# A change to a kernel

A Trainium2 kernel in Tile for eight cores. Each change is traced through the code before it is run; then its result is given, and at the end why.

## The inputs

From the reference program:

~~~python
kernel_name = 'mk_hybrid_d1_jaxref_r8_6f90a3'
~~~

The reference program's inputs, by name, type and shape, before any split over the cores:

~~~text
L0_attn_a_x: bfloat16 [4, 1024, 128]
L0_attn_a_w_attn: bfloat16 [256, 128]
L0_attn_a_b_attn: bfloat16 [256]
L0_attn_a_w_k2: bfloat16 [128, 128]
L0_attn_a_b_k2: bfloat16 [128]
L0_attn_a_w_proj: bfloat16 [128, 128]
L0_attn_a_b_proj: bfloat16 [128]
L0_attn_b_W_in: bfloat16 [128, 512]
L0_attn_b_conv_w: bfloat16 [256, 1, 4]
L0_attn_b_conv_b: bfloat16 [256]
L0_attn_b_W_x: bfloat16 [256, 96]
L0_attn_b_W_dt: bfloat16 [64, 256]
L0_attn_b_b_dt: bfloat16 [256]
L0_attn_b_A_log: bfloat16 [256, 16]
L0_attn_b_D: bfloat16 [256]
L0_attn_b_W_out: bfloat16 [256, 128]
L0_ffn_sw1: bfloat16 [128, 256]
L0_ffn_sw2: bfloat16 [128, 256]
L0_ffn_sw3: bfloat16 [256, 128]
L0_ffn_ew1: bfloat16 [8, 128, 256]
L0_ffn_ew2: bfloat16 [8, 128, 256]
L0_ffn_ew3: bfloat16 [8, 256, 128]
L0_ffn_rw: bfloat16 [128, 8]
L0_ffn_rb: bfloat16 [8]
~~~

## The kernel

This version passes the check below. Parts that the changes do not touch are left out, as marked.

~~~python
import contextlib
import numpy as np
from concourse import mybir, bass
from concourse.libnrt import PhysicalAddress
from concourse.kernels.custom_comms.operand import DstId, remote_transfer
from concourse.kernels.custom_comms.subchip_allgather import plan
A = mybir.ActivationFunctionType
O = mybir.AluOpType
BF, HF, F32, U32 = mybir.dt.bfloat16, mybir.dt.float16, mybir.dt.float32, mybir.dt.uint32
T, D = 1024, 128
LS = [256, 512, 256]
NCH = len(LS)
ST = [sum(LS[:c]) for c in range(NCH)]
SC = 8.0 ** -0.5
def input_shard_spec():
    return {
        "L0_attn_a_x": (("core_a", "core_b"), None, None),
        "L0_attn_a_w_k2": ("hbm", None),
        "L0_attn_a_b_k2": ("hbm",),
        "L0_attn_b_W_dt": (None, "hbm"),
        "L0_attn_b_b_dt": ("hbm",),
        "L0_attn_b_A_log": ("hbm", None),
        "L0_attn_b_D": ("hbm",),
    }
class K:
    pass
def kernel(tc, ins, outs):
    nc = tc.nc
    V, S, G, PE = nc.vector, nc.scalar, nc.gpsimd, nc.tensor
    i_ = lambda n: ins["L0_" + n]
    k = K()
    with contextlib.ExitStack() as st:
        P = st.enter_context(tc.sbuf_pool(name="sb", bufs=1))
        PS = st.enter_context(tc.psum_pool(name="ps", bufs=1))
        DR = st.enter_context(tc.tile_pool(name="dr", bufs=1, space=bass.MemoryType.DRAM))
        def sb(name, shape, dt=HF, bufs=1):
            return P.tile(shape, dt, tag=name, name=name, bufs=bufs)
        def pt_(tag, bufs, shape=None, dt=F32):
            return PS.tile(shape or [128, 512], dt, tag=tag, name=tag, bufs=bufs)
        def pv():
            return pt_("pv", 1)
        def ab(dt=F32):
            return pt_("ab", 6, [128, 512] if dt == F32 else [128, 1024], dt)
        def acc():
            return pt_("acc", 1)
        def exp_table():
            if k.table != "exp":
                S.preload_act_table_set("natural_log_exp_and_others")
                k.table = "exp"
        def silu_table():
            if k.table != "silu":
                S.preload_act_table_set("silu_and_others")
                k.table = "silu"
# ... lines 54 to 61 left out
        def send(slot, src_of, dst_of):
            for arm in tc.SwitchCoreId([mybir.EngineType.Pool], n=128):
                me = plan(2, 0)[arm.pa.phys]
                tr = []
                for d, w in enumerate(me.writes):
                    pa = PhysicalAddress.from_phys(w.dst)
                    tr.append(remote_transfer(
                        dst_ids=[DstId(rid=pa.rid, pnc=pa.pnc)], dma_engine_mask=w.engines,
                        remote_sem=cc.sems[slot].sem, src=src_of(d), dst=dst_of(me.rank)))
                cc.remote_dma_fused(tr)
# ... lines 72 to 81 left out
        blk = (ii[:, None] // 32 == ii[None] // 32) & (ii[:, None] % 32 < 8) & (ii[None] % 32 < 8)
# ... lines 83 to 188 left out
        G.memset(nhalf[:], -0.5)
        def rstd(mv, ve, n, act=False):
            if act:
                exp_table()
                S.activation(ve[:, 0:n], mv[:, 0:n, 1], A.Ln, bias=epsc[:])
                S.activation(ve[:, 0:n], ve[:, 0:n], A.Exp, scale=-0.5)
                return
            V.tensor_scalar(ve[:, 0:n], mv[:, 0:n, 1], 1e-5, None, op0=O.add)
            G.tensor_tensor(ve[:, 0:n], ve[:, 0:n], nhalf[:, 0:n], op=O.pow)
        wpad = sb("wpad", [128, 3, 256], BF)
        selb = sb("selb", [64, 256], BF)
        def weights():
            V.tensor_copy(selb[:], sel)
            k.wps = ab(), ab()
            for m in range(3):
                PE.matmul(k.wps[m // 2][:, (m % 2) * 256:(m % 2) * 256 + 256], lhsT=wnat[:, m, :], rhs=selb[:], start=True, stop=True)
        def weights2():
            V.tensor_copy(wpad[:, 0:2, :].rearrange("p a b -> p (a b)"), k.wps[0][:])
            S.copy(wpad[:, 2, :], k.wps[1][:, 0:256])
        bcol = sb("bcol", [128, 2, 3], F32)
        bt = sb("bt", [128, 2], F32)
        def biases():
            ps = ab()
            for g in range(2):
                PE.matmul(ps[:, 3 * g:3 * g + 3], lhsT=selb[:, g * 128:(g + 1) * 128], rhs=bnat[:], start=(g == 0), stop=(g == 1))
            V.tensor_copy(bcol[:], ps[:, 0:6].rearrange("p (g m) -> p g m", g=2))
            V.tensor_scalar(bcol[:, :, 1], bcol[:, :, 1], row8, None, op0=O.add)
            V.tensor_scalar(bt[:], bcol[:, :, 2], 0.01 * SC, None, op0=O.mult)
        sq = sb("sq", [64, 2, D], F32)
        nr_ = sb("nr_", [64, 2], F32)
        half = sb("half", [64, 2], F32)
        G.memset(half[:], 0.5)
        def bound1():
            V.tensor_tensor(sq[:], wnat[:, 0:2, :], wnat[:, 0:2, :], op=O.mult)
            V.tensor_reduce(nr_[:], sq[:], axis=mybir.AxisListType.X, op=O.add)
            G.tensor_tensor(nr_[:], nr_[:], half[:], op=O.pow)
        def bound2():
            ba_ = sb("ba_", [64, 2], F32)
            pr_ = sb("pr_", [64, 1], F32)
            V.scalar_tensor_tensor(ba_[:], bnat[:, 0:2], -1.0, bnat[:, 0:2], op0=O.mult, op1=O.max)
            V.scalar_tensor_tensor(nr_[:], nr_[:], 11.32, ba_[:], op0=O.mult, op1=O.add)
            V.tensor_tensor(pr_[:], nr_[:, 0:1], nr_[:, 1:2], op=O.mult)
            k.pr = pr_
        def bound3():
            pr_ = k.pr
            mb = sb("mb", [1, 1], F32)
            fl = sb("fl", [1, 1], mybir.dt.int32)
            ps = ab()
            PE.matmul(ps[0:1, 0:8], lhsT=pr_[:], rhs=headsel, start=True, stop=True)
            V.tensor_reduce(mb[:], ps[0:1, 0:8], axis=mybir.AxisListType.X, op=O.max)
            V.tensor_scalar(fl[:], mb[:], 60.0 / SC, None, op0=O.is_gt)
            k.fl = fl
        def flag():
            k.flag = nc.values_load(k.fl[0:1, 0:1], engines=(mybir.EngineType.PE, mybir.EngineType.DVE), min_val=0, max_val=1)
        def true_max(cs):
            with tc.If(k.flag > 0):
                nm = sb("nm", [128, 8, 32], HF)
                mrow = sb("mrow", [128, 8, 2], F32)
                V.memset(nm[:], 0.0)
                for t in range(ST[cs[0]] // 128, (ST[cs[-1]] + LS[cs[-1]]) // 128):
                    ts = slice(t * 128, t * 128 + 128)
                    w = (t + 1) * 128
                    for h in range(8):
                        g, j = h // 4, h % 4
                        rows = slice(32 * j, 32 * j + 8)
                        for i, o in enumerate(range(0, w, 512)):
                            n = min(512, w - o)
                            ps = ab()
                            PE.matmul(ps[:, 0:n], lhsT=qT[rows, g, ts], rhs=kT[rows, g, o:o + n], start=True, stop=True, tile_position=(32 * j, 0))
                            if o + n == w:
                                V.scalar_tensor_tensor(ps[:, n - 128:n], strict, -1e30, ps[:, n - 128:n], op0=O.mult, op1=O.add)
                            V.tensor_reduce(mrow[:, h, i:i + 1], ps[:, 0:n], axis=mybir.AxisListType.X, op=O.max)
                    V.tensor_reduce(mrow[:, :, 0], mrow[:, :, 0:(w + 511) // 512], axis=mybir.AxisListType.X, op=O.max)
                    V.tensor_scalar(nm[:, :, 8], mrow[:, :, 0], -1.0, None, op0=O.mult)
                    pt = ab(HF)
                    for g in range(2):
                        PE.transpose(pt[:, g * 128:(g + 1) * 128], nm[:, 4 * g:4 * g + 4, :].rearrange("p j i -> p (j i)"), idh)
                    V.tensor_tensor(qT[:, :, ts], qT[:, :, ts], pt[:, 0:256].rearrange("p (g t) -> p g t", g=2), op=O.add)
        xn = sb("xn", [128, 8, D])
        xnT = sb("xnT", [128, T + 1])
        qT = sb("qT", [128, 2, T])
        kT = sb("kT", [128, 2, T])
        qaT = sb("qaT", [128, 2, T])
        kaT = sb("kaT", [128, 2, T])
        katok = sb("katok", [128, 8, 256])
        vsh = sb("vsh", [128, 8, 64])
        k.S = None
        xst = sb("xst", [128, 8, 6], F32)
        xmv = sb("xmv", [128, 8, 2], F32)
        xve = sb("xve", [128, 8], F32)
        def xstats(lo, hi):
            a, b = lo // 128, hi // 128
            for t in range(a, b):
                V.bn_stats(xst[:, t, :], xt[:, t, :])
            for t in range(a, b):
                V.bn_aggr(xmv[:, t, :], xst[:, t, :])
        def xrstd(lo, hi):
            a, b = lo // 128, hi // 128
            rstd(xmv[:, a:b], xve[:, a:b], b - a)
        def xapply(lo, hi):
            a, n = lo // 128, (hi - lo) // 128
            ps = ab(HF)
            for t in range(a, a + n):
                V.tensor_scalar(xn[:, t, :], xt[:, t, :], xmv[:, t, 0:1], xve[:, t:t + 1], op0=O.subtract, op1=O.mult)
            for t in range(n):
                PE.transpose(ps[:, t * 128:(t + 1) * 128], xn[:, a + t, :], idh)
            V.tensor_copy(xnT[:, lo:hi], ps[:, 0:hi - lo])
        def qk(lo, hi):
            w = hi - lo
            for g in range(2):
                gs = slice(g * 128, g * 128 + 128)
                p1 = ab()
                PE.matmul(p1[:, 0:w], lhsT=wpad[:, 0, gs], rhs=xnT[:, lo:hi], start=True, stop=True)
                V.tensor_scalar(qT[:, g, lo:hi], p1[:, 0:w], bcol[:, g, 0:1], None, op0=O.add)
                p1 = ab()
                PE.matmul(p1[:, 0:w], lhsT=wpad[:, 1, gs], rhs=xnT[:, lo:hi], start=True, stop=True)
                S.activation(kT[:, g, lo:hi], p1[:, 0:w], A.Identity, bias=bcol[:, g, 1:2])
        def vproj(lo, hi):
            ps = ab()
            a, n = lo // 128, (hi - lo) // 128
            for t in range(n):
                PE.matmul(ps[:, t * 64:(t + 1) * 64], lhsT=xnT[:, lo + t * 128:lo + t * 128 + 128], rhs=vsel[:], start=(t == 0), stop=(t == n - 1))
            V.tensor_copy(vaug[:, a:a + n, :, 0:8], ps[:, 0:n * 64].rearrange("p (t h i) -> p t h i", t=n, h=8))
        def qaka(lo, hi):
            w = hi - lo
            for g in range(2):
                gs = slice(g * 128, g * 128 + 128)
                V.scalar_tensor_tensor(qaT[:, g, lo:hi], qT[:, g, lo:hi], 0.02, qT[:, g, lo:hi], op0=O.mult, op1=O.min)
                p2 = ab()
                PE.matmul(p2[:, 0:w], lhsT=wpad[:, 2, gs], rhs=xnT[:, lo:hi], start=True, stop=True)
                S.activation(kaT[:, g, lo:hi], p2[:, 0:w], A.Tanh, bias=bt[:, g:g + 1], scale=0.01 * SC)
                V.tensor_scalar(kaT[:, g, lo:hi], kaT[:, g, lo:hi], 0.5 * SC, 0.5 * SC, op0=O.mult, op1=O.add)
        def vshift(ts):
            ps = ab()
            for t in ts:
                o = t * 128 + 1
                PE.matmul(ps[:, (t - ts[0]) * 64:(t - ts[0] + 1) * 64], lhsT=xnT[:, o:o + 128], rhs=vsel[:], start=(t == ts[0]), stop=(t == ts[-1]))
            n = len(ts)
            V.tensor_copy(vsh[:, ts[0]:ts[0] + n, :], ps[:, 0:n * 64].rearrange("p (t f) -> p t f", t=n))
        def katoks(lo, hi):
            a, n = lo // 128, (hi - lo) // 128
            for g in range(2):
                ps = ab(HF)
                for t in range(n):
                    PE.transpose(ps[:, t * 128:(t + 1) * 128], kaT[:, g, lo + t * 128:lo + t * 128 + 128], idh)
                V.tensor_copy(katok[:, a:a + n, g * 128:(g + 1) * 128], ps[:, 0:n * 128].rearrange("p (t f) -> p t f", t=n))
        class Attn:
            def __init__(self, c):
                self.c, self.kb0, self.L, self.s0 = c, ST[c] // 128, LS[c], ST[c]
                kb0 = self.kb0
                if LS[c] == 512:
                    packs = [[(kb, 0)] for kb in range(kb0)] + [[(kb0, 0)], [(kb0 + 1, 1), (kb0 + 3, 3)], [(kb0 + 2, 2)]]
                else:
                    packs = [[(kb, 0), (kb + 1, 0)] for kb in range(0, kb0, 2)] + [[(kb0, 0), (kb0 + 1, 1)]]
                self.work = [(g, pk) for g in range(2) for pk in packs]
                self.i = 0
                self.pend = []
                self.y = [None, None]
                self.late = []
            def score(self):
                c, L, s0 = self.c, self.L, self.s0
                g, pk = self.work[self.i]
                self.i += 1
                off, segs = 0, []
                for kb, dq in pk:
                    segs.append((kb, dq, off, L - 128 * dq))
                    off += L - 128 * dq
                pts = [sb("pt", [128, 2, 512], BF, 4) for _ in range(2)]
                s_ = [ab() for _ in range(4)]
                for kb, dq, o, w in segs:
                    for j in range(4):
                        rows = slice(32 * j, 32 * j + 32)
                        PE.matmul(s_[j][:, o:o + w], lhsT=kT[rows, g, kb * 128:kb * 128 + 128],
                                  rhs=qT[rows, g, s0 + 128 * dq:s0 + L], start=True, stop=True, tile_position=(32 * j, 0))
                for j in range(4):
                    S.activation(pts[j // 2][:, j % 2, 0:off], s_[j][:, 0:off], A.Exp, scale=SC)
                for pt in pts:
                    for kb, dq, o, w in segs:
                        if kb >= self.kb0:
                            G.affine_select(out=pt[:, :, o:o + 128], in_=pt[:, :, o:o + 128], pattern=[[0, 2], [1, 128]],
                                            compare_op=O.is_ge, fill=0.0, base=0, channel_multiplier=-1)
                self.pend.append((g, pts, segs))
            def pvmm(self):
                g, pts, segs = self.pend.pop(0)
                first = self.y[g] is None
                if first:
                    self.y[g] = pv()
                last = self.kb0 + 2 if self.L == 512 else self.kb0 + 1
                for kb, dq, o, w in segs:
                    for j in range(4):
                        PE.matmul(self.y[g][32 * j:32 * j + 32, 128 * dq:self.L], lhsT=vaug[:, kb, 4 * g + j, :], rhs=pts[j // 2][:, j % 2, o:o + w],
                                  start=first, stop=(kb == last), tile_position=(0, 32 * j))
                    first = False
                if segs[-1][0] == last:
                    self.finish(g)
            def fin(self):
                while self.late:
                    self.late.pop(0)()
            def step(self, n=1):
                if k.table == "silu":
                    exp_table()
                for _ in range(n):
                    if self.i < len(self.work):
                        self.score()
                        self.fin()
                        if len(self.pend) > 1:
                            self.pvmm()
                    elif self.pend:
                        self.fin()
                        self.pvmm()
                    else:
                        self.fin()
            def gen(self):
                while self.i < len(self.work) or self.pend or self.late:
                    self.step(1)
                    yield
            def finish(self, g):
                kb0, L, n = self.kb0, self.L, self.L // 128
                ysb = sb("ysb", [128, 512], F32, 2)
                V.tensor_copy(ysb[:, 0:L], self.y[g][:, 0:L])
                ytp = ab()
                for t in range(n):
                    PE.transpose(ytp[:, t * 128:(t + 1) * 128], ysb[:, t * 128:(t + 1) * 128], idf)
                self.late.append(lambda: self.finish2(g, ytp))
            def finish2(self, g, ytp):
                kb0, L, n = self.kb0, self.L, self.L // 128
                rec = sb("rec", [128, 4, 4], F32, 2)
                yt4 = ytp[:, 0:L].rearrange("p (t j i) -> p t j i", t=n, j=4)
                V.reciprocal(rec[:, 0:n], yt4[:, :, :, 8])
                tsl = slice(kb0, kb0 + n)
                V.tensor_tensor(yar[:, tsl, 4 * g:4 * g + 4, 0:8], yt4[:, :, :, 0:8], rec[:, 0:n].unsqueeze(3).to_broadcast([128, n, 4, 8]), op=O.mult)
                V.tensor_tensor(eau[:, tsl, 4 * g:4 * g + 4, 0:8], vsh[:, tsl].rearrange("p t (h i) -> p t h i", h=8)[:, :, 4 * g:4 * g + 4],
                                yar[:, tsl, 4 * g:4 * g + 4, 0:8], op=O.subtract)
        def ma_gen(c):
            LO = LS[c] // 2
            ysend = sb(f"ysend{c}", [128, 2, 2, LO], HF, 1)
            mas = {}
            def scores(tp, jp):
                if jp == 0:
                    mas[tp] = sb("w4", [128, 4, 512], HF, 4)[:].rearrange("p j (a q) -> p j a q", q=128)
                s_ = ab(), ab()
                for tt in range(2):
                    t = ST[c] // 128 + 2 * tp + tt
                    ts = slice(t * 128, t * 128 + 128)
                    for g in range(2):
                        for jj in range(2):
                            rows = slice(32 * (2 * jp + jj), 32 * (2 * jp + jj) + 8)
                            PE.matmul(s_[jj][:, tt * 256 + g * 128:tt * 256 + g * 128 + 128], lhsT=kaT[rows, g, ts], rhs=qaT[rows, g, ts],
                                      start=True, stop=True, tile_position=(rows.start, 0))
                for jj in range(2):
                    V.tensor_tensor(mas[tp][:, 2 * jp + jj], s_[jj][:].rearrange("p (a q) -> p a q", q=128),
                                    strict.unsqueeze(1).to_broadcast([128, 4, 128]), op=O.mult)
            for tp in range(LS[c] // 256):
                scores(tp, 0)
                yield
                scores(tp, 1)
                yield
                yT = acc()
                ma = mas[tp]
                for tt in range(2):
                    t = ST[c] // 128 + 2 * tp + tt
                    ts = slice(t * 128, t * 128 + 128)
                    sn = None
                    if t < 7:
                        sp = ab()
                        for g in range(2):
                            so = sp[:, g * 128:g * 128 + 128]
                            PE.matmul(so, lhsT=katok[:, t, g * 128:g * 128 + 128], rhs=eau[:, t, 4 * g:4 * g + 4, :].rearrange("p j i -> p (j i)"), start=(g == 0), stop=(g == 1 and k.S is None))
                            if k.S is not None:
                                PE.matmul(so, lhsT=idh, rhs=k.S[:, g, :], start=False, stop=(g == 1))
                        sn = sb("Sst", [128, 2, 128], HF, 3)
                        V.tensor_tensor(sn[:], sp[:, 0:256].rearrange("p (g f) -> p g f", g=2), blockm.unsqueeze(1).to_broadcast([128, 2, 128]), op=O.mult)
                    for g in range(2):
                        yo = yT[:, g * 256 + tt * 128:g * 256 + tt * 128 + 128]
                        PE.matmul(yo, lhsT=yar[:, t, 4 * g:4 * g + 4, :].rearrange("p j i -> p (j i)"), rhs=idh, start=(tt == 0 and g == 0), stop=False)
                        for j in range(4):
                            PE.matmul(yo[32 * j:32 * j + 32], lhsT=eau[:, t, 4 * g + j, :], rhs=ma[:, j, tt * 2 + g, :], start=False, stop=(tt == 1 and g == 1 and t == 0), tile_position=(0, 32 * j))
                    if k.S is not None:
                        for g in range(2):
                            yo = yT[:, g * 256 + tt * 128:g * 256 + tt * 128 + 128]
                            PE.matmul(yo, lhsT=k.S[:, g, :], rhs=qaT[:, g, ts], start=False, stop=(tt == 1 and g == 1))
                    if sn is not None:
                        k.S = sn
                    yield
                if LO == 128:
                    V.tensor_copy(ysend[:].rearrange("p h g t -> p g h t"), yT[:].rearrange("p (g h t) -> p g h t", g=2, h=2))
                else:
                    V.tensor_copy(ysend[:, tp], yT[:].rearrange("p (g t) -> p g t", g=2))
                yield
            send(c, lambda d: ysend[:, d], lambda s: yfull[c][:, s])
        x1, x2, x3 = [[sb(f"x{i}_{c}", [128, LS[c] // 256, D], F32) for c in range(NCH)] for i in (1, 2, 3)]
        x4 = [sb(f"x4_{c}", [128, LS[c] // 256, D], BF) for c in range(NCH)]
# ... lines 481 to 483 left out
        def proj(c):
            n = LS[c] // 256
            cc.wait_inc(cc.sems[c], 16, acquire=[yfull[c][:]], expected_ns=2500)
            ps = ab()
            for t in range(n):
                o = ps[:, t * 128:(t + 1) * 128]
                PE.matmul(o, lhsT=ones[:, 0:128], rhs=bprh[:], start=(t == 0), stop=False)
                for s in range(2):
                    for g in range(2):
                        PE.matmul(o, lhsT=yfull[c][:, s, g, t * 128:(t + 1) * 128], rhs=wpp[:, 2 * s + g, :], start=False, stop=(t == n - 1 and s == 1 and g == 1))
            V.tensor_tensor(fl_(x1[c]), ps[:, 0:n * 128], fl_(xo[c]), op=O.add)
        def normT(tiles, xT, act=False):
            n = len(tiles)
            xf = sb("xf", [128, 2, D], HF, 2)
            stt = sb("stt", [128, 2, 6], F32, 3)
            mv = sb("mv", [128, 2, 2], F32, 3)
            ve = sb("ve", [128, 2], F32, 3)
            for t, x_ in enumerate(tiles):
                V.bn_stats(stt[:, t, :], x_)
            for t in range(n):
                V.bn_aggr(mv[:, t, :], stt[:, t, :])
            rstd(mv, ve, n, act)
            yield
            for t, x_ in enumerate(tiles):
                V.tensor_scalar(xf[:, t, :], x_, mv[:, t, 0:1], ve[:, t:t + 1], op0=O.subtract, op1=O.mult)
            ps = ab(HF)
            for t in range(n):
                PE.transpose(ps[:, t * 128:(t + 1) * 128], xf[:, t, :], idh)
            yield
            V.tensor_copy(xT[:, 0:n * 128], ps[:, 0:n * 128])
        EXP = [8] + list(range(8))
        class FFN:
            def __init__(self, tiles, act=False):
                self.act = act
                self.tiles, self.n, self.N = tiles, len(tiles), 128 * len(tiles)
                self.xT = sb("xT", [128, 256], HF, 2)
            def gen(self):
                yield from normT([t[0] for t in self.tiles], self.xT, self.act)
                self.sl = sb("sl", [128, 9, 512], HF, 1)
                yield from self.a([8])
                yield from self.gates()
                yield from self.a(range(2, 8))
                yield from self.b()
            def gates(self):
                n = self.n
                lg = ab()
                for t in range(n):
                    o = lg[:, t * 8:t * 8 + 8]
                    PE.matmul(o, lhsT=self.xT[:, t * 128:(t + 1) * 128], rhs=rw[:], start=(t == 0), stop=False)
                    PE.matmul(o, lhsT=ones[:, 0:128], rhs=rb[:], start=False, stop=(t == n - 1))
                lgs, mx, mi, mf, gd, gw, g1, g2 = [sb(nm, [128, 2, w], dt, 2) for nm, w, dt in (
                    ("lgs", 8, F32), ("mx", 8, F32), ("mi", 8, U32), ("mf", 2, F32), ("gd", 1, F32), ("gw", 2, F32), ("g1", 8, F32), ("g2", 8, F32))]
                gt = self.gt = sb("gt", [128, 2, 8], HF, 2)
                V.tensor_copy(lgs[:, 0:n], lg[:, 0:n * 8].rearrange("p (t e) -> p t e", t=n))
                for t in range(n):
                    V.max(mx[:, t, :], lgs[:, t, :])
                V.tensor_tensor(gd[:, 0:n], mx[:, 0:n, 0:1], mx[:, 0:n, 1:2], op=O.subtract)
                self.a1(range(0, 2))
                silu_table()
                S.activation(gd[:, 0:n], gd[:, 0:n], A.Tanh, scale=0.5)
                for t in range(n):
                    V.max_index(mi[:, t, :], mx[:, t, :], lgs[:, t, :])
                V.tensor_copy(mf[:, 0:n], mi[:, 0:n, 0:2])
                yield
                V.tensor_scalar(gw[:, 0:n, 0:1], gd[:, 0:n], 0.5, 0.5, op0=O.mult, op1=O.add)
                V.tensor_scalar(gw[:, 0:n, 1:2], gd[:, 0:n], -0.5, 0.5, op0=O.mult, op1=O.add)
                for t in range(n):
                    V.tensor_scalar(g1[:, t, :], iota8, mf[:, t, 0:1], gw[:, t, 0:1], op0=O.is_equal, op1=O.mult)
                    V.tensor_scalar(g2[:, t, :], iota8, mf[:, t, 1:2], gw[:, t, 1:2], op0=O.is_equal, op1=O.mult)
                V.tensor_tensor(gt[:, 0:n], g1[:, 0:n], g2[:, 0:n], op=O.add)
                yield
            def a1(self, es):
                for _ in self.a(es):
                    pass
            def a(self, es):
                silu_table()
                N = self.N
                per = 512 // (2 * N)
                es = list(es)
                for i in range(0, len(es), per):
                    blk = es[i:i + per]
                    w = 2 * N * len(blk)
                    sf = ab()[:]
                    for q, e in enumerate(blk):
                        for h in range(2):
                            o = (2 * q + h) * N
                            PE.matmul(sf[:, o:o + N], lhsT=w1[:, e, h * 128:(h + 1) * 128], rhs=self.xT[:, 0:N], start=True, stop=True)
                    if N == 256 or blk[0] == 8:
                        so = self.sl[:].rearrange("p a b -> p (a b)")[:, blk[0] * 512:blk[0] * 512 + w]
                        S.activation(so, sf[:, 0:w], A.Silu)
                    else:
                        S.activation(self.sl[:, blk[0]:blk[0] + len(blk), 0:256], sf[:, 0:w].rearrange("p (a b) -> p a b", a=len(blk)), A.Silu)
                    yield
            def b(self):
                N, n, xT, gt = self.N, self.n, self.xT, self.gt
                xg = sb("xg", [128, 8, 256], HF, 1)
                da = acc()
                pend = []
                per = 512 // N
                def down():
                    e, hh = pend.pop(0)
                    for h in range(2):
                        for t in range(n):
                            PE.matmul(da[:, t * 128:(t + 1) * 128], lhsT=hh[:, h * N + t * 128:h * N + (t + 1) * 128], rhs=w3[:, e, h, :],
                                      start=(e == 8 and h == 0 and t == 0), stop=(e == 7 and h == 1 and t == n - 1))
                def gate(e0):
                    s_ = ab()
                    for e in range(per):
                        for t in range(n):
                            o = e * N + t * 128
                            PE.matmul(s_[:, o:o + 128], lhsT=gt[:, t, e0 + e:e0 + e + 1].to_broadcast([128, 128]), rhs=idh,
                                      start=(o == 0), stop=(o == 384))
                    V.tensor_tensor(xg[:, e0:e0 + per, 0:N], s_[:].rearrange("p (b c) -> p b c", b=per), xT[:, 0:N].unsqueeze(1).to_broadcast([128, per, N]), op=O.mult)
                todo = list(range(0, 8, per))
                for e in EXP:
                    xr = xT[:, 0:N] if e == 8 else xg[:, e, 0:N]
                    s_ = ab()
                    for h in range(2):
                        PE.matmul(s_[:, h * N:(h + 1) * N], lhsT=w2[:, e, h * 128:(h + 1) * 128], rhs=xr, start=True, stop=True)
                    hh = sb("hh", [128, 512], HF, 3)
                    V.tensor_tensor(hh[:, 0:2 * N], self.sl[:, e, 0:2 * N], s_[:, 0:2 * N], op=O.mult)
                    pend.append((e, hh))
                    if e == 8:
                        gate(todo.pop(0))
                        if todo:
                            gate(todo.pop(0))
                    elif todo and e % 2 == 0:
                        gate(todo.pop(0))
                    if len(pend) > 1:
                        down()
                    yield
                while pend:
                    down()
                yield
                for t, (xi, xo_) in enumerate(self.tiles):
                    V.tensor_tensor(xo_, da[:, t * 128:(t + 1) * 128], xi, op=O.add)
        tl1 = lambda c: [(x1[c][:, t, :], x2[c][:, t, :]) for t in range(LS[c] // 256)]
        tl2 = lambda c: [(x3[c][:, t, :], x4[c][:, t, :]) for t in range(LS[c] // 256)]
        wk = sb("wk", [128, 2, 4, D])
        cbf = sb("cbf", [128, 2], F32)
        na = sb("na", [128, 16], F32)
        dd = sb("dd", [128, 128])
# ... lines 626 to 629 left out
        def late_consts():
            S.activation(na[:], alog[:], A.Exp)
            G.memset(wpz[:], 0.0)
            G.tensor_copy(wpz[:, :, :, 0:8], wpn[:].rearrange("p (s j i) -> p s j i", s=4, j=4))
            G.tensor_scalar(bpr2[:], bpr[:], 2.0, None, op0=O.mult)
            G.tensor_copy(bprh[:], bpr2[:])
        def late_consts1():
            V.tensor_copy(idb[:], idh)
            ps = ab(BF)
            for s in range(4):
                PE.transpose(ps[:, s * 128:(s + 1) * 128], wpz[:, s].rearrange("p j i -> p (j i)"), idb[:])
            V.tensor_copy(wpp[:].rearrange("p s d -> p (s d)"), ps[:, 0:512])
        def late_consts2():
            G.memset(xm[0][:, 0:4], 0.0)
            G.tensor_scalar(na[:], na[:], -1.0, None, op0=O.mult)
            for o in range(2):
                for q in range(4):
                    G.tensor_tensor(wk[:, o, q, :], winx[:, o, :], cwb[:, o, :, q], op=O.mult)
            G.tensor_copy(cbf[:], cb[:])
            G.tensor_copy(dcf[:], dcol[:])
            G.tensor_scalar(dd[:], idf, dcf[:, 0:1], None, op0=O.mult)
        def mamba_in(c, act=False):
            LO = LS[c] // 2
            xT = sb("xT2", [128, 256], HF, 2)
            yield from normT([x2[c][:, t, :] for t in range(LO // 128)], xT, act)
            send(NCH + c, lambda d: xT[:, 0:LO], lambda s: xm[c][:, 4 + s * LO:4 + (s + 1) * LO])
        class Mamba:
            def __init__(self, c):
                self.c, self.L = c, LS[c]
            def head(self):
                c, L = self.c, self.L
                cc.wait_inc(cc.sems[NCH + c], 16, acquire=[xm[c][:]], expected_ns=2500)
                silu_table()
                xc = self.xc = sb("xc", [128, 2, 512], HF, 2)
                for o in range(2):
                    s_ = ab()
                    for q in range(4):
                        PE.matmul(s_[:, 0:L], lhsT=wk[:, o, q, :], rhs=xm[c][:, 1 + q:1 + q + L], start=(q == 0), stop=(q == 3))
                    S.activation(xc[:, o, 0:L], s_[:, 0:L], A.Silu, bias=cbf[:, o:o + 1])
                    yield
                zp = ab()
                PE.matmul(zp[:, 0:L], lhsT=winz[:], rhs=xm[c][:, 4:4 + L], start=True, stop=True)
                self.zs = sb("zs", [128, 512], HF, 2)
                S.activation(self.zs[:, 0:L], zp[:, 0:L], A.Silu)
                if c + 1 < NCH:
                    V.tensor_copy(xm[c + 1][:, 0:4], xm[c][:, L:L + 4])
                xd = ab()
                for o in range(2):
                    PE.matmul(xd[0:96, 0:L], lhsT=wx[:, o, :], rhs=xc[:, o, 0:L], start=(o == 0), stop=(o == 1))
                yield
                xds = self.xds = sb("xds", [96, 512], HF, 2)
                V.tensor_copy(xds[:, 0:L], xd[0:96, 0:L])
                scr = DR.tile([32, L], HF, tag=f"scr{c}", name=f"scr{c}")
                nc.sync.dma_start(out=scr[:, :], in_=xds[64:96, 0:L])
                self.bcs = []
                per = 512 // L
                for q in range(0, 4, per):
                    bc = sb("bc", [128, 2, 2048], HF, 2)
                    bv = bc[:, :, 0:4 * per * L].rearrange("p w (n l) -> p w n l", l=L)
                    for w in range(2):
                        nc.sync.dma_start(out=bv[:, w], in_=scr[16 * w + 4 * q:16 * w + 4 * (q + per), :].unsqueeze(0).to_broadcast([128, 4 * per, L]))
                    for i in range(per):
                        self.bcs.append(bv[:, :, 4 * i:4 * i + 4])
                dl = ab()
                PE.matmul(dl[:, 0:L], lhsT=bdt[:], rhs=ones[:, 0:L], start=True, stop=False)
                PE.matmul(dl[:, 0:L], lhsT=wdt[:], rhs=xds[0:64, 0:L], start=False, stop=True)
                t1 = sb("t1", [128, 512], F32)
                self.delta = delta = sb("delta", [128, 512], F32, 2)
                exp_table()
                S.activation(t1[:, 0:L], dl[:, 0:L], A.Abs)
                S.activation(t1[:, 0:L], t1[:, 0:L], A.Exp, scale=-1.0)
                S.activation(t1[:, 0:L], t1[:, 0:L], A.Ln, bias=1.0)
                yield
                V.scalar_tensor_tensor(delta[:, 0:L], dl[:, 0:L], 0.0, t1[:, 0:L], op0=O.max, op1=O.add)
                self.u = sb("u", [128, 512], HF, 2)
                V.tensor_tensor(self.u[:, 0:L], delta[:, 0:L], xc[:, 0, 0:L], op=O.mult)
                self.hn = sb("hn", [128, 16], HF, 2)
                self.yp, self.hcs, self.dAs, self.bbs = None, [], [], []
            def decay(self, q):
                exp_table()
                L = self.L
                per = 512 // L
                if q % per == 0:
                    self.w4 = sb("w4", [128, 4, 512], HF, 4)[:].rearrange("p a b -> p (a b)")[:, 0:4 * per * L].rearrange("p (a b) -> p a b", b=L)
                dA = self.w4[:, q % per * 4:q % per * 4 + 4]
                for n in range(4):
                    S.activation(dA[:, n], self.delta[:, 0:L], A.Exp, scale=na[:, 4 * q + n:4 * q + n + 1])
                self.dAs.append(dA)
            def drive(self, q):
                L, bc = self.L, self.bcs[q]
                bb = sb("bb", [128, 4, 512], HF, 2)
                w = 512 // L
                for n in range(0, 4, w):
                    G.tensor_tensor(bb[:, n:n + w, 0:L], bc[:, 0, n:n + w, 0:L], self.u[:, 0:L].unsqueeze(1).to_broadcast([128, w, L]), op=O.mult)
                self.bbs.append(bb)
            def scans(self):
                L = self.L
                w = 512 // L
                self.drive(0)
                for q in range(4):
                    if q < 3:
                        self.drive(q + 1)
                    hs, bc = sb("hs", [128, 4, 512], HF, 4), self.bcs[q]
                    for n in range(4):
                        V.tensor_tensor_scan(hs[:, n, 0:L], self.dAs[q][:, n], self.bbs[q][:, n, 0:L], 0.0 if k.h is None else k.h[:, 4 * q + n:4 * q + n + 1], O.mult, O.add)
                        yield
                    V.tensor_copy(self.hn[:, 4 * q:4 * q + 4], hs[:, :, L - 1])
                    last = q == 3
                    if not last:
                        for n in range(0, 2, w):
                            G.tensor_tensor(hs[:, n:n + w, 0:L], hs[:, n:n + w, 0:L], bc[:, 1, n:n + w, 0:L], op=O.mult)
                    n0 = 0 if last else 2
                    V.tensor_tensor(hs[:, n0:4, 0:L], hs[:, n0:4, 0:L], bc[:, 1, n0:4, 0:L], op=O.mult)
                    self.hcs.append(hs)
                    if self.c > 0 and q > 0:
                        self.ysum(q - 1)
                    yield
            def ysum(self, q):
                L = self.L
                if self.yp is None:
                    self.yp = pv() if self.c > 0 else acc()
                    PE.matmul(self.yp[:, 0:L], lhsT=dd[:], rhs=self.xc[:, 0, 0:L], start=True, stop=False)
                for n in range(4):
                    PE.matmul(self.yp[:, 0:L], lhsT=idh, rhs=self.hcs[q][:, n, 0:L], start=False, stop=(q == 3 and n == 3))
            def tail(self):
                for q in range(4) if self.c == 0 else [3]:
                    self.ysum(q)
                k.h = self.hn
                c, L = self.c, self.L
                ym = sb("ym", [128, 512], HF, 2)
                V.tensor_tensor(ym[:, 0:L], self.yp[:, 0:L], self.zs[:, 0:L], op=O.mult)
                send(2 * NCH + c, lambda d: ym[:, d * (L // 2):(d + 1) * (L // 2)], lambda s: yrec[c][:, s])
        def mamba_out(c):
            n = LS[c] // 256
            cc.wait_inc(cc.sems[2 * NCH + c], 16, acquire=[yrec[c][:]], expected_ns=2500)
            ps = ab()
            for t in range(n):
                for s in range(2):
                    PE.matmul(ps[:, t * 128:(t + 1) * 128], lhsT=yrec[c][:, s, t * 128:(t + 1) * 128], rhs=wo[:, s, :], start=(t == 0 and s == 0), stop=(t == n - 1 and s == 1))
            V.tensor_tensor(fl_(x3[c]), ps[:, 0:n * 128], fl_(x2[c]), op=O.add)
        def bcast(c):
            cc.remote_dma_broadcast_einops(every[c][:], fl_(x4[c]), remote_sem=cc.sems[3 * NCH + c], repeat="R p f -> S p R f")
        def store(c):
            n = LS[c] // 256
            cc.wait_inc(cc.sems[3 * NCH + c], 16, acquire=[every[c][:]], expected_ns=3000)
            ev = every[c][:].rearrange("p (b r) (t d) -> p b r t d", b=4, t=n)
            ov = outs[0][:, ST[c]:ST[c] + LS[c], :].rearrange("b (r t p) d -> p b r t d", r=2, t=n)
            for r_ in range(2):
                for t in range(n):
                    (nc.sync if r_ else nc.scalar).dma_start(out=ov[:, :, r_, t], in_=ev[:, :, r_, t])
        def along(main, *side, n=None):
            while n is None or n > 0:
                if next(main, k) is k:
                    return
                for g, m in side:
                    take(g, m)
                n = None if n is None else n - 1
        def take(g, n):
            for _ in range(n):
                next(g, k)
        R = [(0, 256), (256, 768), (768, 1024)]
        ET = mybir.EngineType
        with tc.manual_schedule(engines={ET.Activation, ET.DVE, ET.PE, ET.Pool}):
# ... lines 793 to 806 left out
            AT = [Attn(c) for c in range(NCH)]
            M = [Mamba(c) for c in range(NCH)]
# ... lines 809 to 813 left out
            true_max([1])
            a1, a2 = AT[1].gen(), AT[2].gen()
            vproj(*R[0])
            vshift([0, 1])
            take(a1, 1)
            AT[0].pvmm()
            qaka(*R[0])
            AT[0].pvmm()
            AT[0].fin()
            katoks(*R[0])
            take(a1, 1)
            late_consts()
            m0 = ma_gen(0)
            take(m0, 1)
            take(a1, 1)
            take(m0, 1)
            vproj(*R[1])
            take(m0, 1)
            take(a1, 1)
            along(m0)
            xstats(*R[2])
            xrstd(*R[2])
            take(a1, 1)
            late_consts1()
            xapply(*R[2])
            qk(*R[2])
            true_max([2])
            proj(0)
            f = FFN(tl1(0)).gen()
            take(f, 1)
            vproj(*R[2])
            vshift([2, 3, 4, 5, 6, 7])
            take(f, 1)
            AT[1].fin()
            take(f, 6)
            qaka(*R[1])
            qaka(*R[2])
            late_consts2()
            take(f, 4)
            take(a1, 1)
            take(f, 3)
            take(a1, 1)
            along(f)
            i0 = mamba_in(0)
            take(i0, 1)
            katoks(*R[1])
            along(i0)
            along(a1)
            katoks(*R[2])
            m1 = ma_gen(1)
            h = M[0].head()
            along(h, n=3)
            take(m1, 1)
            along(h)
            for q in range(4):
                M[0].decay(q)
            take(m1, 7)
            s0 = M[0].scans()
            along(m1, (s0, 2))
            along(a2, (s0, 2), n=1)
            proj(1)
            f = FFN(tl1(1)).gen()
            along(f, (s0, 1), n=2)
            take(f, 9)
            take(s0, 3)
            along(s0, (a2, 0))
            M[0].tail()
            along(f, n=4)
            take(a2, 1)
            along(f, n=3)
            take(a2, 1)
            along(f)
            along(mamba_in(1))
            along(a2)
            h = M[1].head()
            m2 = ma_gen(2)
            take(m2, 2)
            along(h)
            M[1].decay(0)
            along(m2)
            M[1].decay(1)
            s1 = M[1].scans()
            take(s1, 2)
            proj(2)
            mamba_out(0)
            f = FFN(tl1(2) + tl2(0)).gen()
            along(f, (s1, 1), n=3)
            take(f, 8)
            M[1].decay(2)
            M[1].decay(3)
            along(f, (s1, 1))
            along(mamba_in(2), (s1, 1))
            bcast(0)
            along(s1)
            M[1].tail()
            along(M[2].head())
            for q in range(4):
                M[2].decay(q)
            store(0)
            s2 = M[2].scans()
            take(s2, 4)
            mamba_out(1)
            f = FFN(tl2(1)).gen()
            along(f, (s2, 1), n=3)
            along(f, (s2, 2), n=8)
            along(s2)
            M[2].tail()
            along(f)
            bcast(1)
            store(1)
            mamba_out(2)
            along(FFN(tl2(2)).gen())
            bcast(2)
            store(2)
~~~

## The check

Each version is built for the chip and then run in the instruction-level simulator with its race detector on. The run must end, and the outputs must be finite and agree with the reference within bounds. A version can fail by a data race, a semaphore race, a deadlock, NaN or inf, wrong values, a read of memory that it has not written, or a refusal by the build. The simulator fills memory that was never written with NaN and refuses most reads of bytes that still belong to an earlier tile. Tile gives a tile its slot at its first write; tiles of one tag take their slots in the order in which the code first writes them, while other ready work may be reordered; a deadlock over slots is found when the kernel is built. The race detector takes semaphore waits and drains, with what follows from them, as order. Queue order serves between TensorE's matmuls and transposes, except in the row-tile case below; on another engine it does not order a compute instruction's write after an earlier compute instruction's read, whatever the distance. It also counts as data races, when nothing orders them, two engines on one PSUM bank and 32-partition quadrant, reads included; two matmuls from different row tiles of one tiling mode into one bank and quadrant; and two Pool instructions in which different Q7 cores both read or both write the same 16 partitions, the cores being counted from each operand's start partition. A wait on an engine's compute instruction covers its earlier compute instructions. Most reads of SBUF or PSUM bytes last written under another tensor's name are refused, padding included.

## Change 1, to the kernel above

~~~diff
--- before.py
+++ after.py
@@ -244,6 +244,7 @@
             with tc.If(k.flag > 0):
                 nm = sb("nm", [128, 8, 32], HF)
                 mrow = sb("mrow", [128, 8, 2], F32)
+                ps, pt = ab(), ab(HF)
                 V.memset(nm[:], 0.0)
                 for t in range(ST[cs[0]] // 128, (ST[cs[-1]] + LS[cs[-1]]) // 128):
                     ts = slice(t * 128, t * 128 + 128)
@@ -253,14 +254,12 @@
                         rows = slice(32 * j, 32 * j + 8)
                         for i, o in enumerate(range(0, w, 512)):
                             n = min(512, w - o)
-                            ps = ab()
                             PE.matmul(ps[:, 0:n], lhsT=qT[rows, g, ts], rhs=kT[rows, g, o:o + n], start=True, stop=True, tile_position=(32 * j, 0))
                             if o + n == w:
                                 V.scalar_tensor_tensor(ps[:, n - 128:n], strict, -1e30, ps[:, n - 128:n], op0=O.mult, op1=O.add)
                             V.tensor_reduce(mrow[:, h, i:i + 1], ps[:, 0:n], axis=mybir.AxisListType.X, op=O.max)
                     V.tensor_reduce(mrow[:, :, 0], mrow[:, :, 0:(w + 511) // 512], axis=mybir.AxisListType.X, op=O.max)
                     V.tensor_scalar(nm[:, :, 8], mrow[:, :, 0], -1.0, None, op0=O.mult)
-                    pt = ab(HF)
                     for g in range(2):
                         PE.transpose(pt[:, g * 128:(g + 1) * 128], nm[:, 4 * g:4 * g + 4, :].rearrange("p j i -> p (j i)"), idh)
                     V.tensor_tensor(qT[:, :, ts], qT[:, :, ts], pt[:, 0:256].rearrange("p (g t) -> p g t", g=2), op=O.add)
@@ -421,7 +420,7 @@
                                 yar[:, tsl, 4 * g:4 * g + 4, 0:8], op=O.subtract)
         def ma_gen(c):
             LO = LS[c] // 2
-            ysend = sb(f"ysend{c}", [128, 2, 2, LO], HF, 1)
+            ysend = sb(f"ysend{c % 2}", [128, 2, 2, LO], HF, 1)
             mas = {}
             def scores(tp, jp):
                 if jp == 0:
@@ -513,13 +512,17 @@
             V.tensor_copy(xT[:, 0:n * 128], ps[:, 0:n * 128])
         EXP = [8] + list(range(8))
         class FFN:
-            def __init__(self, tiles, act=False):
-                self.act = act
+            def __init__(self, tiles, act=False, alt=False):
+                self.act, self.alt = act, alt
                 self.tiles, self.n, self.N = tiles, len(tiles), 128 * len(tiles)
                 self.xT = sb("xT", [128, 256], HF, 2)
             def gen(self):
                 yield from normT([t[0] for t in self.tiles], self.xT, self.act)
-                self.sl = sb("sl", [128, 9, 512], HF, 1)
+                self.sl8 = sb("sl8", [128, 512], HF, 2)
+                if self.alt:
+                    self.sl = sb("w4", [128, 4, 512], HF, 4)[:].rearrange("p a b -> p (a b)")
+                else:
+                    self.sl = sb("sl", [128, 8, 512], HF, 1)[:].rearrange("p a b -> p (a b)")
                 yield from self.a([8])
                 yield from self.gates()
                 yield from self.a(range(2, 8))
@@ -568,16 +571,16 @@
                         for h in range(2):
                             o = (2 * q + h) * N
                             PE.matmul(sf[:, o:o + N], lhsT=w1[:, e, h * 128:(h + 1) * 128], rhs=self.xT[:, 0:N], start=True, stop=True)
-                    if N == 256 or blk[0] == 8:
-                        so = self.sl[:].rearrange("p a b -> p (a b)")[:, blk[0] * 512:blk[0] * 512 + w]
-                        S.activation(so, sf[:, 0:w], A.Silu)
-                    else:
-                        S.activation(self.sl[:, blk[0]:blk[0] + len(blk), 0:256], sf[:, 0:w].rearrange("p (a b) -> p a b", a=len(blk)), A.Silu)
+                    so = self.sl8[:, 0:w] if blk[0] == 8 else self.sl[:, blk[0] * 2 * N:blk[0] * 2 * N + w]
+                    S.activation(so, sf[:, 0:w], A.Silu)
                     yield
             def b(self):
                 N, n, xT, gt = self.N, self.n, self.xT, self.gt
-                xg = sb("xg", [128, 8, 256], HF, 1)
-                da = acc()
+                if self.alt:
+                    xg = sb("w4", [128, 4, 512], HF, 4)[:].rearrange("p a b -> p (a b)")[:, 0:1024].rearrange("p (e t) -> p e t", e=8)
+                else:
+                    xg = sb("xg", [128, 8, 256], HF, 1)
+                da = pv() if self.alt else acc()
                 pend = []
                 per = 512 // N
                 def down():
@@ -601,7 +604,7 @@
                     for h in range(2):
                         PE.matmul(s_[:, h * N:(h + 1) * N], lhsT=w2[:, e, h * 128:(h + 1) * 128], rhs=xr, start=True, stop=True)
                     hh = sb("hh", [128, 512], HF, 3)
-                    V.tensor_tensor(hh[:, 0:2 * N], self.sl[:, e, 0:2 * N], s_[:, 0:2 * N], op=O.mult)
+                    V.tensor_tensor(hh[:, 0:2 * N], self.sl8[:, 0:2 * N] if e == 8 else self.sl[:, e * 2 * N:(e + 1) * 2 * N], s_[:, 0:2 * N], op=O.mult)
                     pend.append((e, hh))
                     if e == 8:
                         gate(todo.pop(0))
@@ -837,19 +840,23 @@
             late_consts1()
             xapply(*R[2])
             qk(*R[2])
+            take(a1, 1)
             true_max([2])
+            vproj(*R[2])
+            vshift([2, 3, 4, 5, 6, 7])
             proj(0)
             f = FFN(tl1(0)).gen()
             take(f, 1)
-            vproj(*R[2])
-            vshift([2, 3, 4, 5, 6, 7])
+            take(a1, 1)
             take(f, 1)
             AT[1].fin()
             take(f, 6)
             qaka(*R[1])
             qaka(*R[2])
             late_consts2()
-            take(f, 4)
+            take(f, 2)
+            take(a1, 1)
+            take(f, 2)
             take(a1, 1)
             take(f, 3)
             take(a1, 1)
@@ -859,36 +866,38 @@
             katoks(*R[1])
             along(i0)
             along(a1)
-            katoks(*R[2])
             m1 = ma_gen(1)
+            take(a2, 1)
+            take(m1, 3)
+            take(a2, 1)
+            take(m1, 1)
             h = M[0].head()
-            along(h, n=3)
-            take(m1, 1)
-            along(h)
+            along(h, (m1, 1))
             for q in range(4):
                 M[0].decay(q)
-            take(m1, 7)
+            along(m1)
+            katoks(*R[2])
             s0 = M[0].scans()
-            along(m1, (s0, 2))
-            along(a2, (s0, 2), n=1)
+            along(a2, (s0, 2), n=3)
             proj(1)
             f = FFN(tl1(1)).gen()
             along(f, (s0, 1), n=2)
-            take(f, 9)
-            take(s0, 3)
-            along(s0, (a2, 0))
+            along(f, (s0, 1), n=9)
+            along(s0)
             M[0].tail()
-            along(f, n=4)
+            along(f, n=2)
+            take(a2, 1)
+            along(f, n=3)
             take(a2, 1)
             along(f, n=3)
             take(a2, 1)
             along(f)
             along(mamba_in(1))
             along(a2)
+            m2 = ma_gen(2)
+            take(m2, 3)
             h = M[1].head()
-            m2 = ma_gen(2)
-            take(m2, 2)
-            along(h)
+            along(h, (m2, 1))
             M[1].decay(0)
             along(m2)
             M[1].decay(1)
@@ -904,24 +913,26 @@
             along(f, (s1, 1))
             along(mamba_in(2), (s1, 1))
             bcast(0)
+            take(s1, 1)
+            along(M[2].head(), (s1, 1))
+            for q in range(4):
+                M[2].decay(q)
             along(s1)
             M[1].tail()
-            along(M[2].head())
-            for q in range(4):
-                M[2].decay(q)
+            s2 = M[2].scans()
             store(0)
-            s2 = M[2].scans()
-            take(s2, 4)
+            take(s2, 6)
             mamba_out(1)
             f = FFN(tl2(1)).gen()
-            along(f, (s2, 1), n=3)
-            along(f, (s2, 2), n=8)
+            along(f, (s2, 2), n=11)
             along(s2)
             M[2].tail()
-            along(f)
+            along(f, n=4)
+            mamba_out(2)
+            f2 = FFN(tl2(2), alt=True).gen()
+            along(f, (f2, 2))
             bcast(1)
+            along(f2)
+            bcast(2)
             store(1)
-            mamba_out(2)
-            along(FFN(tl2(2)).gen())
-            bcast(2)
             store(2)
~~~

### Trace

1. The hunks in order.
   - `true_max`: one `ps` and one `pt` (tag `ab`, 6 PSUM slots) per call, where every trip made its own.
   - `ma_gen`: tag `ysend{c % 2}`, so chunks 0 and 2 share one single-slot buffer.
   - `FFN`: `sl8` (2 slots) split from `sl`; with `alt`, `sl` and `xg` come from tag `w4` (4 slots) and `da` from `pv` instead of `acc`.
   - `a` and `b`: flat indices into `sl`.
   - Schedule: `a1`, `vproj`, `vshift`, `katoks`, `a2`, `m1`, `m2`, `M[2].head`, the decays, `mamba_out(2)`, `f2`, `bcast` and `store` move.

2. `true_max`. Row tiles change with j = h % 4, and all j now write the one bank `ps`. Can two row tiles meet there? Between matmul j=0 and matmul j=1 stands `V.tensor_reduce(mrow..., ps[:, 0:n])`. The second matmul overwrites what that reduce reads, so Tile makes it wait for DVE, and DVE had waited for the first matmul. At w=1024 the two trips of one head use the same row tile and are separated likewise. `pt` at trip t+1 waits for the qT add of trip t. Cost is parallelism only.

3. `ysend0`. Chunks 0 and 2 both have LO=128, so the shapes agree. Chunk 2's `V.tensor_copy(ysend...)` must follow the remote read of chunk 0. That read is `src=src_of(d)` in `send`, an accessor of the tile. `xT2` (2 slots, three chunks) has the same reuse through the same `send`, so the release covers remote reads. The copy rewrites the whole tile before the send.

4. FFN indices. N=256: per=1, w=512; expert e sits at e*512, the last ending at 4096 = 8*512. N=128: per=2; blocks start at 0, 2, 4, 6, i.e. at columns 0, 512, 1024, 1536, each 512 wide, ending at 2048. Inside a block, `o = (2*q+h)*N` puts expert e at e*256, which is what `self.sl[:, e*2*N:(e+1)*2*N]` reads. Expert 8 writes `sl8[:, 0:2N]` and reads the same. For `alt`, 2048 columns fit `[128, 4, 512]` exactly; `xg` is 8*128=1024 columns. Bytes: sl 9216 → 8192, sl8 +2048, ysend2 −1024: net zero.

5. `w4` slots, in first-write order: m0 #1; m1 #2, #3; M[0] #4, #5; m2 #6; M[1] #7 to #10; M[2] #11, #12; `alt` sl #13, xg #14. When M[0] decays, m1 has made 3+1+4=8 of 10 steps, so #2 is finished (step 4) and #1 long before. #11 and #12 need M[1]'s q=0 and q=1 scanned. Count of `s1`: 2, +3=5, then `f` has 21 yields with 11 used, so +10=15, `mamba_in` +2=17, +1=18, and M[2].head's four yields finish its 20. M[2]'s decays therefore follow all of M[1]'s scans. #13 and #14 come after `along(s2)`. No wait points forward.

6. `M[2].head` before `M[1].tail`. `xc`, `zs`, `xds`, `delta`, `u` have two slots, and M[2] takes M[0]'s. `bc` has two slots: M[2]'s pair needs M[1]'s q=2 and q=3 tiles free. The head issues those DMAs after its third yield, when side `s1` has already run its final resumption. `k.h` is read inside `scans` only once `s2` is advanced, after `M[1].tail()`. M[1]'s `yp` holds `pv` meanwhile, and M[2].head uses only `ab`.

7. a1 and its data. AT[1] has 5 packs per g; step n scores index n−1 and multiplies index n−2. Step 6, now before `true_max([2])`, finishes g=0 and leaves `finish2` pending. That needs `vsh` tiles 2 to 5, written by `vshift([2,...,7])`, which now stands before step 7. `true_max([2])` changes qT columns 768 to 1023, while AT[1] reads 256 to 767. Before step 2 both AT[0] `pvmm` calls are done, so `pv` is handed over.

8. a2 and katok. AT[2] starts after `along(a1)`, so `pv` and the 4 `pt` slots are clear. m1 reads `katok` tiles 2 to 5, from `katoks(*R[1])`; tile 6 is wanted only by m2, after `katoks(*R[2])`.

9. Does a pinned `ytp` jam `ab`? AT[2] has made 2+3=5 steps when `proj(1)` starts; step 5 multiplies index 3, the last pack of g=0, so `finish(0)` writes `ytp`. It is freed by `finish2`, in step 6, after 13 steps of `f`. Those need many `ab` tiles, and their DVE work precedes `finish2` on DVE. A strict rotation of the six slots would close a cycle. Tile, however, allocates slots from a free pool, so five slots serve: each `sf`, `lg`, `s_` is consumed before the next few are written, and step 6 needs 4 beside `ytp`. In the a1 case the DVE work before `finish2` needs few slots and none forms a cycle.

10. Activation tables. The Trainium skill's page on ScalarE activation LUTs warns that a function missing from the active set gives wrong values without a fault. `a` calls `silu_table()` once, then yields. Do Exp steps fall between its Silus? In FFN 0, `a1` runs between steps 1 and 2 (normT) and then after step 8, where `b` has begun; in FFN 1, `a2` runs from step 13, `b` again starting after 11. Scans, m1 and m2 issue no ACT work. All Silus see their set.

11. f beside f2. After `n=11` and `n=4`, `f` is at 15 of 21, so f2 makes 12 steps beside it. `da` of `f` is in `acc`, of f2 in `pv`, free since `M[2].tail`. Banks differ. `hh` has 3 slots: at f step 20 one of f's remains; f2 steps 9 and 10 add two, and f step 21 drains its last before f2's next. `xT`, `sl8`, `gt` and the gate tiles have two slots, f's and f2's. `sl` and `xg` of `f` are untouched by f2.

12. Remote order. Each wait follows its send in program order: slot 7 (`M[1].tail`) before `mamba_out(1)`, slot 8 (`M[2].tail`) before `mamba_out(2)`, `bcast(1)` after `along(f, (f2, 2))` runs f to its end and writes x4[1]. Two broadcasts are now outstanding together, on distinct `cc.sems` and distinct `every[c]`. Any local counter inside the helper is not printed.

13. Weighing. Nothing printed yields a certain fault. The riskiest new access is `ytp` held through FFN 1, closed by free-pool allocation with five slots left; next is `w4` under `alt`, closed by the finished scans. A slot deadlock at build is the leading way to be wrong. The forecast is a pass.

Verdict before the run: it passes the check (chance of passing: 77 in 100).

### Result

The version passed the check.

## Why change 1 passed

A near version deadlocked:

~~~text
concourse.bass_interp.DeadlockException: Deadlock detected!
Tile ab_1094 (needed by I-1090, BassTileConditionalBlock from kernel.py::244) is waiting for a slot of tag 'ab' (without tag= or offset=, a tile's tag is its name) of pool 'ps' (bufs=6); only 1 of that tag's slots is held (by ab_1085), but this control-flow block can't start until as many are free as its body uses.
If the tiles on a line above must be live at the same time, raise bufs= for their tag or give some of them another tag.
Core 0, ins I-1219, InstMatmult from kernel.py::310 deadlocked waiting for instruction I-1215, InstMatmult from kernel.py::265 to start in instruction I-1219
[cut]
~~~

From that version to this one:

~~~diff
--- before.py
+++ after.py
@@ -245,4 +245,5 @@
                 nm = sb("nm", [128, 8, 32], HF)
                 mrow = sb("mrow", [128, 8, 2], F32)
+                ps, pt = ab(), ab(HF)
                 V.memset(nm[:], 0.0)
                 for t in range(ST[cs[0]] // 128, (ST[cs[-1]] + LS[cs[-1]]) // 128):
@@ -254,5 +255,4 @@
                         for i, o in enumerate(range(0, w, 512)):
                             n = min(512, w - o)
-                            ps = ab()
                             PE.matmul(ps[:, 0:n], lhsT=qT[rows, g, ts], rhs=kT[rows, g, o:o + n], start=True, stop=True, tile_position=(32 * j, 0))
                             if o + n == w:
@@ -261,5 +261,4 @@
                     V.tensor_reduce(mrow[:, :, 0], mrow[:, :, 0:(w + 511) // 512], axis=mybir.AxisListType.X, op=O.max)
                     V.tensor_scalar(nm[:, :, 8], mrow[:, :, 0], -1.0, None, op0=O.mult)
-                    pt = ab(HF)
                     for g in range(2):
                         PE.transpose(pt[:, g * 128:(g + 1) * 128], nm[:, 4 * g:4 * g + 4, :].rearrange("p j i -> p (j i)"), idh)
~~~

The weak place is `true_max([2])`. `take(a1, 1)` directly before it is AT[1]'s sixth step. That step multiplies the fifth and last g=0 pack, so `finish(0)` writes `ytp` from tag `ab`. Only `finish2` in the seventh step frees it, and that step comes after the `tc.If` block. One of six slots is therefore held across the block.

The message states the deciding rule: a control-flow block cannot start until as many slots are free as its body uses. The near version called `ps = ab()` in every inner trip and `pt = ab(HF)` in every outer one. Its message names `BassTileConditionalBlock` waiting for tag `ab` with only `ab_1085` held; `ytp` is the one `ab` tile in the printed code that is written before the block and last read after it. Five free slots did not suffice, so that body counted all six. The release lay behind the block, which closed the cycle. The two matmuls named are likely `vproj`'s, after the block, and `PE.transpose` inside it.

`ps, pt = ab(), ab(HF)` before the loops makes the body use two slots, and five are free. Reusing one bank stays ordered, because each `V.tensor_reduce` stands between successive matmuls.

The kernel before the change also allocated per trip. It was protected because only five a1 steps preceded `true_max([2])`, so AT[1] had written no `ytp` yet, and those of AT[0] had been read in `AT[0].fin()`.

On a chip. No chip run of this version is shown, and a pass in the simulator leaves that open.

The trace in hindsight. The forecast was right, but no step reached the deciding rule. Step 7 saw `finish2` pending across `true_max([2])` and checked only `vsh`, qT and `pv`, not the slots of `ab`. Step 2's "Cost is parallelism only" holds as the price of the hoist but misses what it buys: the hoist cuts the block's demand from six `ab` slots to two, and without it the build deadlocks. Step 9 came nearest, asking whether a held `ytp` jams `ab`, but its closure by "a free pool" fits only code outside a control-flow block and overlooks that a block needs all its slots at once. Step 10's "then after step 8" is inexact: a1 next runs after ten steps of FFN 0; its last Silu is in step 8, so the conclusion stands. The pass settles step 9's slot doubt, at the build, and step 12's unprinted counter, in the simulator only.

To carry over. When a schedule change moves work across a Tile `tc.If` block, count the slots of each tag still held at its entry by tiles that its body does not use, and the slots its body uses, and check that the two together fit in `bufs`. A tile freed only after the block counts as held.
